# A change to a kernel

A Trainium2 kernel in raw Bass. Each change is traced through the code before it is run; then its result is given, and at the end why.

## The inputs

From the reference program:

~~~python
kernel_name = 'mk_adaln_d1_jaxref_r8_900f2b'
~~~

The reference program's inputs, by name, type and shape:

~~~text
L0_attn_x: float32 [8, 512, 128]
L0_attn_W_in: float32 [384, 128]
L0_attn_W_zxbcdt: float32 [772, 128]
L0_attn_conv_w: float32 [512, 4]
L0_attn_conv_b: float32 [512]
L0_attn_dt_bias: float32 [4]
L0_attn_A_log: float32 [4]
L0_attn_D_param: float32 [4]
L0_attn_norm_pre_w: float32 [128]
L0_attn_norm_gated_w: float32 [256]
L0_attn_W_out: float32 [128, 256]
L0_ffn_w_router: float32 [128, 8]
L0_ffn_w1: float32 [8, 128, 512]
L0_ffn_b1: float32 [8, 512]
L0_ffn_w2: float32 [8, 512, 128]
L0_ffn_b2: float32 [8, 128]
L0_c: float32 [8, 128]
L0_wmod: float32 [128, 768]
~~~

## The kernel

This version passes the check below. Parts that the changes do not touch are left out, as marked.

~~~python
import numpy as np
import concourse.bass as bass
from concourse import mybir
from contextlib import ExitStack
P = 128
F32 = mybir.dt.float32
ALU = mybir.AluOpType
ACT = mybir.ActivationFunctionType
AX = mybir.AxisListType.X
EPS = 1e-5
BIG = 1.0e30
WHOLE = 12582912.0
TOPK = 2
I32, U32 = mybir.dt.int32, mybir.dt.uint32
def wait(eng, sem, value):
    if isinstance(value, int) and value <= 0:
        return
    eng.wait_ge(sem, value)
def slots(eng, n, lag, body):
    for s in range(lag):
        body(s)
    with eng.Fori(lag, n) as s:
        body(s)
    for s in range(n, n + lag):
        body(s)
def few_slots(n, ahead, lag, body):
    for s in range(-ahead, n + lag):
        body(s, s % 2)
def inside(i, n):
    return not isinstance(i, int) or 0 <= i < n
def build(nc, x, W_in, W_z, conv_w, conv_b, dt_bias, A_log, D_param, norm_pre_w, norm_gated_w, W_out,
          w_router, w1, b1, w2, b2, c_in, wmod, consts, out):
    NB, T, D = x.shape
    NC = T // P
    NT = NB * NC
    NX = norm_gated_w.shape[0] // P
    DI = NX * P
    NH = A_log.shape[0]
    HD = DI // NH
    NBLK = NX + 2
    KC = conv_w.shape[1]
    NE, _, HID = w1.shape
    NK = HID // P
    XB0, DT0 = DI, DI + NBLK * P
    assert D == P and T == 512
    NTOK = NB * T
    RING = 32
    AHEAD = 26
    FLY = 8
    EARLY_TILES = 2
    READ = 8
    TK = NT + NE - 1
    TILES = TOPK * TK
    TKP = (TK + READ - 1) // READ * READ
    ROW = 3 * P + 4
    C = layout(NB, NC, NE, TK)
    row_d = nc.dram_tensor("token_rows", [NTOK, 3 * P], F32, kind="Internal").ap()
    sum_d = nc.dram_tensor("half_summed_rows", [TK * P, ROW], F32, kind="Internal").ap()
    mod_d = nc.dram_tensor("modulation_rows", [4, NB, P], F32, kind="Internal").ap()
    with ExitStack() as ctx:
        def sb(name, shape, dt=F32):
            return ctx.enter_context(nc.sbuf_tensor(name, shape, dt))
        def pb(name, shape, dt=F32):
            return ctx.enter_context(nc.psum_tensor(name, shape, dt))
        def sem(name):
            return ctx.enter_context(nc.semaphore(name))
        x_sb = sb("x_sb", [P, NB, NC, P])
# ... lines 68 to 73 left out
        ident, triS, triI = cst[:, 0:P], cst[:, P:2 * P], cst[:, 2 * P:3 * P]
# ... lines 75 to 78 left out
        NR = NE * NK + NBLK + NX + 1 + NB
# ... lines 80 to 92 left out
        modrow = sb("modrow", [NB, 4, P])
# ... lines 94 to 97 left out
        mod = sb("mod", [P, 6, NB])
        gsign = sb("gsign", [NB, 2, P])
        gabs = sb("gabs", [NB, 2, P])
        gaB = sb("gaB", [P, NB, P])
        woB = sb("woB", [P, NB, NX, P])
        gbB = sb("gbB", [P, NB, P])
# ... lines 104 to 106 left out
        rstd = sb("rstd", [P, NT])
        nmr = sb("nmr", [P, NT])
# ... lines 109 to 112 left out
        big = sb("big", [P, 8, T])
        t1, t2, sq, rb = (big[:, i, :] for i in range(4, 8))
        hq = sb("hq", [P, 2, 2, T])
        xbcT = sb("xbcT", [P, 2, NBLK, T])
# ... lines 117 to 143 left out
        ms = sb("ms", [P, 2, 1])
        rg = sb("rg", [P, 2, 1])
        nhalf = sb("nhalf", [P, 1])
        xh2 = [big[:, 2 * i:2 * i + 2, :].rearrange("p b t -> p (b t)") for i in range(2)]
        xm = [big[:, 4 + 2 * i:6 + 2 * i, :].rearrange("p b t -> p (b t)") for i in range(2)]
        h2T = M4
        shB, scB = (xbcT[:, 0, 2 * i:2 * i + 2, :].rearrange("p k (a d) -> p (k a) d", d=P) for i in range(2))
        NP = 2 * NC
        NA = NT * NE
        def part(i, n):
            return hold[:, i:i + n]
        eq, rest, place, where = (part(i * NA, NA).rearrange("p (a e) -> p a e", e=NE) for i in range(4))
# ... lines 156 to 163 left out
        NV = 3
# ... lines 165 to 196 left out
        bank = [pb(f"bank{i}", [P, 512]) for i in range(8)]
        s_cst, s_wts, s_moe = sem("constants_loaded"), sem("weights_loaded"), sem("moe_weights_loaded")
        s_x = [sem(f"x_loaded_{b}") for b in range(NB)]
        s_cst2 = sem("tables_loaded")
        s_one, s_pre, s_prd, s_pra = sem("memsets_done"), sem("prep_pe"), sem("prep_dve"), sem("prep_act")
# ... lines 202 to 204 left out
        s_st, s_stc, s_rs, s_rl2 = sem("stats_part"), sem("stats_done"), sem("rstd_ready"), sem("rstf_step")
# ... lines 206 to 219 left out
        b_sd, b_S, b_Y, b_yo, b_yd, b_ys, b_yz, b_ss = (sem("b_sdec"), sem("b_state"), sem("b_Y"), sem("b_yo"), sem("b_yd"),
                                                        sem("b_ysum"), sem("b_yz"), sem("b_ss"))
        b_ms, b_rg, b_yT, b_yTe, b_O, b_x2 = (sem("b_ms"), sem("b_rg"), sem("b_yT"), sem("b_yT_evac"), sem("b_out"),
                                              sem("b_x2"))
        s_link = sem("softplus_link")
        s_mr2 = sem("mod_rows_product")
        s_mr, s_md, s_mb = sem("mod_rows"), sem("mod_rows_stored"), sem("mod_rows_spread")
        c_nm, c_xh, c_sx, c_xm, c_T, c_ev, c_lg = (sem("c_offsets"), sem("c_normalised"), sem("c_scaled"), sem("c_shifted"),
                                                   sem("c_transposed"), sem("c_columns"), sem("c_logits"))
        c_h2 = [sem(f"c_rows_stored_{g}") for g in range(NB // 2)]
        s_xr, s_gr, s_bl, s_blank = sem("x_rows_stored"), sem("gate_rows_stored"), sem("blank_rows_stored"), sem("blank_ready")
        c_link, c_exi, c_exp = sem("c_link"), sem("c_exp_in"), sem("c_exp")
        c_nv = sem("c_normalised_too")
# ... lines 233 to 241 left out
        HALF = NT * NH // 2
        dt_bank = (5, 6)
        def half(ap, g):
            return ap[:, g * HALF:(g + 1) * HALF]
        def flat(ap):
            return ap[:, :, :].rearrange("p a h -> p (a h)")
        def first_at(b, c, chunk_no):
            return isinstance(b, int) and NC * b + c == chunk_no
        block = ctx.enter_context(nc.Block())
        LAG_Y, LAG_T, LAG_O = 2, 3, 4
        CONV0, CONV1, CONV_T, CONV2 = -7, -6, -5, -4
        def at(b, par, c, lag):
            db, cc = (c - lag) // NC, (c - lag) % NC
            b2 = b + db
            if not inside(b2, NB):
                return None
            return NC * b2 + cc, b2, (par + db) % 2, cc
        EARLY = NBLK
        def late(i):
            return None if i is None or (isinstance(i[0], int) and i[0] < EARLY) else i
        def run_b(slot, drain):
            def batch(b, par):
                for c in range(NC):
                    slot(b, par, c)
# ... lines 266 to 275 left out
        def phase_b(eng, slot, drain):
            for batch in run_b(slot, drain):
                with eng.Fori(1, NB // 2 - 1) as j:
                    batch(2 * j, 0)
                    batch(2 * j + 1, 1)
        def lane(first, i):
            return first + i if 0 <= i < TK else None
        def landed(eng, sems, g):
            if g >= 0:
                eng.wait_ge(sems[g % FLY], 16 * (g // FLY + 1))
        def by_head(ap):
            return ap.rearrange("p (h q) -> p h q", h=NH)
        def per_head(ap, n):
            return ap.unsqueeze(2).broadcast_to([P, NH, n])
        def tokens(ap, b):
            return ap[:, bass.ds(b, 1), :].rearrange("p b t -> p (b t)")
        def chunk(ap, k):
            return ap[:, :, :, :].rearrange("p b c d -> p (b c) d")[:, bass.ds(k, 1), :].rearrange("p a d -> p (a d)")
        @block.sync
        def _(sp):
            for dst, src in ((cst[:, 0:3 * P], consts[:, 0:3 * P]), (rows[R_B1:R_CB, :], b1.rearrange("e (k p) -> (e k) p", p=P)),
# ... lines 297 to 299 left out
                             (rows[R_C:NR, :], c_in)):
                sp.dma_start(dst, src).then_inc(s_cst, 16)
            def x_load(b):
                sp.dma_start(x_sb[:, b, :, :], x[b, :, :].rearrange("(c p) d -> p c d", p=P)).then_inc(s_x[b], 16)
            for b in range(2):
                x_load(b)
# ... lines 306 to 308 left out
                x_load(b)
            sp.dma_start(cst[:, rope.stop:], consts[:, rope.stop:]).then_inc(s_ids, 16)
            sp.wait_ge(s_mr, 1)
            sp.dma_start(mod_d.rearrange("i b d -> b i d"), modrow[:, :, :]).then_inc(s_md, 16)
            sp.wait_ge(s_md, 16)
            for dst, i in ((gaB, 2), (gbB, 3)):
                sp.dma_start(dst[:, :, :], mod_d[i:i + 1, :, :].broadcast_to([P, NB, P])).then_inc(s_gB, 16)
            sp.wait_ge(s_x[NB - 1], 16)
            sp.dma_start(wr[:, 0:NE], w_router).then_inc(s_moe, 16)
            sp.dma_start(wall[:, :, 0:HID], w1.rearrange("e d h -> d e h")).then_inc(s_moe, 16)
            for k in range(NK):
                sp.dma_start(wall[:, :, W2 + k * P:W2 + (k + 1) * P], w2[:, k * P:(k + 1) * P, :].rearrange("e p d -> p e d")
                             ).then_inc(s_moe, 16)
            sp.dma_start(wall[:, :, WB2:], b2.rearrange("(a e) d -> a e d", a=1).broadcast_to([P, NE, P])).then_inc(s_moe, 16)
            def blanks(first, last):
                sp.dma_start(sum_d[first * P:last * P, :].rearrange("(n p) d -> p n d", p=P),
                             blank[:, :].unsqueeze(1).broadcast_to([P, last - first, ROW])).then_inc(s_bl, 16)
            sp.wait_ge(s_blank, 2)
            blanks(0, TK // 2)
            def fetch(b, par):
                wait(sp, b_z, NC * (b - 1))
                sp.dma_start(hq[:, par, 0, :], tokens(hT, b)).then_inc(s_hq[par], 16)
            def x_rows(b):
                sp.wait_ge(b_x2, NC * (b + 1))
                sp.dma_start(row_d[bass.ds(b * T, T), P:2 * P].rearrange("(c p) d -> p c d", p=P),
                             x_sb[:, bass.ds(b, 1), :, :].rearrange("p b c d -> p (b c) d")).then_inc(s_xr, 16)
            for par in range(2):
                sp.wait_ge(a_h, par + 1)
                fetch(par, par)
            sp.wait_ge(s_gB, 32)
            for b in range(NB):
                sp.dma_start(row_d[b * T:(b + 1) * T, 2 * P:3 * P].rearrange("(c p) d -> p c d", p=P),
                             gbB[:, b:b + 1, :].broadcast_to([P, NC, P])).then_inc(s_gr, 16)
            blanks(TK // 2, TK)
            sp.wait_ge(a_h, NB)
            with sp.Fori(1, NB // 2) as j:
                for par in range(2):
                    fetch(2 * j + par, par)
                    x_rows(2 * j + par - 2)
            sp.wait_ge(b_Y, NC * (NB - 1))
            for i, dst in enumerate((shB, scB)):
                sp.dma_start(dst, mod_d[i:i + 1, :, :].broadcast_to([P, NB, P])).then_inc(s_mb, 16)
            for b in (NB - 2, NB - 1):
                x_rows(b)
            for g in range(NB // 2):
                sp.wait_ge(c_xm, 2 * g + 2)
                for i in range(2):
                    b = 2 * g + i
                    sp.dma_start(row_d[b * T:(b + 1) * T, 0:P].rearrange("(c p) d -> p c d", p=P),
                                 xm[g % 2][:, i * T:(i + 1) * T].rearrange("p (c d) -> p c d", d=P)).then_inc(c_h2[g], 16)
            sp.wait_ge(t_tab, 1)
            for n in range(TK):
                e = sp.value_load(t_exp[0:1, n:n + 1], min_val=0, max_val=NE - 1)
# ... lines 362 to 374 left out
        def _(act):
# ... lines 376 to 378 left out
            for dst, src in ((small[:, 0:NH], dt_bias.rearrange("(a h) -> a h", a=1)),
# ... lines 380 to 383 left out
                             (cw[:, :, :], conv_w.rearrange("(k p) t -> p k t", p=P))):
                act.dma_start(dst, src).then_inc(s_wts, 16)
            act.wait_ge(s_prd, 1)
            nc.scalar.activation(siluc[:, 0, :], cols[:, R_C:NR], ACT.Exp, scale=-1.0).then_inc(s_pra, 1)
            act.wait_ge(s_one, 1)
            def rstds(n, part):
                act.wait_ge(s_stc, n)
                nc.scalar.activation(lnv[:, part], mv[:, 1, part], ACT.Ln, bias=eps[:, 0:1]).then_inc(s_rl2, 1)
                act.wait_ge(s_rl2, n)
                nc.scalar.activation(rstd[:, part], lnv[:, part], ACT.Exp, scale=-0.5).then_inc(s_rs, 1)
            rstds(1, slice(0, NT // 2))
            def conv_first(n, j, o):
                act.wait_ge(b_cv, n + 1)
                wait(act, b_cs, n - 3)
                nc.scalar.activation(acc[j], o[:, :], ACT.Identity, scale=cwh[:, j, KC - 1:KC],
                                     bias=cbh[:, j:j + 1]).then_inc(b_acc, 1)
            def dt_exp(g):
                act.wait_ge(s_dv, 5 * g + 2)
                nc.scalar.activation(half(dts[:, 2, :], g), half(dts[:, 1, :], g), ACT.Exp, scale=-1.0).then_inc(s_da, 1)
            def dt_ln(g):
                act.wait_ge(s_dv, 5 * g + 3)
                nc.scalar.activation(half(dts[:, 4, :], g), half(dts[:, 3, :], g), ACT.Ln).then_inc(s_da, 1)
            def dt_decays(g):
                act.wait_ge(s_dp, g + 1)
                nc.scalar.activation(dec[:, :, g * HALF:(g + 1) * HALF], bank[dt_bank[g]][:, 0:3 * HALF].rearrange(
                    "p (i n) -> p i n", i=3), ACT.Exp).then_inc(s_da, 1)
# ... lines 410 to 455 left out
            def slot(b, par, c):
# ... lines 457 to 473 left out
                if i := at(b, par, c, 0):
# ... lines 475 to 477 left out
                    wait(act, b_St, k - 3)
                    nc.scalar.activation(xB[:, cc, :], bank[2][:, 0:DI + P], ACT.Copy).then_inc(b_Te, 1)
                if i := at(b, par, c, LAG_T):
                    k, _, _, cc = i
                    act.wait_ge(b_yT, k + 1)
                    wait(act, b_O, k - 1)
                    nc.scalar.activation(ynT[:, cc % 2, :], bank[6][:, 0:DI], ACT.Copy).then_inc(b_yTe, 1)
                    wait(act, b_ms, k - 1)
                    nc.scalar.activation(junk[:, :], yz[:, cc % 2, :], ACT.Square, scale=float(DI) ** -0.5,
# ... lines 487 to 495 left out
                if i := at(b, par, c, -1):
                    k, _, _, cc = i
                    wait(act, b_L, k - 1)
                    for h in range(NH):
                        ins = nc.scalar.activation(rhsL[cc % 2][:, h * P:(h + 1) * P], triI, ACT.Copy,
                                                   scale=dtA[:, bass.ds(k, 1), h])
                    ins.then_inc(b_rl, 1)
                if i := at(b, par, c, CONV_T):
                    n, _, _, j = i
# ... lines 505 to 507 left out
                if i := late(at(b, par, c, CONV0)):
                    conv_first(i[0], i[3], bank[i[3] % 2])
            act.wait_ge(s_dv, 4)
            def normalised(b):
                g, i = b // 2, b % 2
                act.wait_ge(c_nm, 1 if b < NB - 2 else 2)
                wait(act, c_sx, b - 3)
                for c in range(NC // 2):
                    k = NC * b + c
                    ins = nc.scalar.activation(xh2[g % 2][:, i * T + c * P:i * T + (c + 1) * P], x_sb[:, b, c, :], ACT.Identity,
                                               scale=rstd[:, k:k + 1], bias=nmr[:, k:k + 1])
                ins.then_inc(c_xh, 1)
            def columns(b):
                act.wait_ge(c_T, b + 1)
                wait(act, c_lg, b - 1)
                nc.scalar.activation(h2T[b % 2][:, :], bank[b % 2][:, :], ACT.Copy).then_inc(c_ev, 1)
            def drain(i):
                if i == 0:
                    act.preload_act_table_set("natural_log_exp_and_others")
                if i == 1:
                    rstds(3, slice(0, NT - NP))
                if i >= 2:
                    normalised(i - 2)
            phase_b(act, slot, drain)
            normalised(3)
            rstds(4, slice(NT - NP, NT))
            columns(0)
            normalised(4)
            columns(1)
            normalised(5)
            columns(2)
            normalised(6)
            columns(3)
            normalised(7)
            for b in range(4, NB):
                columns(b)
            act.wait_ge(c_exi, 2)
            nc.scalar.activation(ex, ex, ACT.Exp).then_inc(c_exp, 1)
            act.preload_act_table(ACT.Gelu_apprx_tanh)
            def gelus(first, i):
                if (n := lane(first, i + 1)) is not None:
                    act.wait_ge(e_T, n + 1)
                    wait(act, e_h, n - 1)
                    nc.scalar.activation(xtT[:, n % 2, :], bank[2 + n % 2][:, 0:P], ACT.Copy).then_inc(e_Te, 1)
                if (g := lane(first, i)) is not None:
                    act.wait_ge(e_h, g + 1)
                    wait(act, e_o, g - 1)
                    for k in range(NK):
                        ins = nc.scalar.activation(gT[g % 2][:, k * P:(k + 1) * P], bank[g % 2][:, k * P:(k + 1) * P],
                                                   ACT.Gelu_apprx_tanh, bias=wc[:, g % 3, WB1 + k:WB1 + k + 1])
                    ins.then_inc(e_g, 1)
            for first in (0, TK):
                for i in range(-1, TK):
# ... lines 561 to 647 left out
            def gather(t):
                landed(pool, e_sc, t - RING)
                landed(pool, e_ld, t - FLY)
                nc.gpsimd.indirect_dma_start(xt[t % RING][:, 0:3 * P], None, row_d,
                                             bass.IndirectOffsetOnAxis(src_ix[:, t:t + 1], 0)).then_inc(e_ld[t % FLY], 16)
# ... lines 653 to 670 left out
        def _(dve):
            def stats(b):
                dve.wait_ge(s_x[b], 16)
                for c in range(NC):
                    ins = nc.vector.bn_stats(st6[:, NC * b + c, :], x_sb[:, b, c, :])
                ins.then_inc(s_st, 1)
            def mean_var(n, part, counted):
                dve.wait_ge(s_st, counted)
                me, mo, qe, qo = (st6[:, part, i] for i in (1, 4, 2, 5))
                mean, var, diff, q = (mv[:, i, part] for i in range(4))
                nc.vector.tensor_tensor(mean, me, mo, ALU.add)
                nc.vector.tensor_tensor(diff, me, mo, ALU.subtract)
                nc.vector.tensor_tensor(q, qe, qo, ALU.add).then_inc(s_ag, 1)
                dve.wait_ge(s_ag, 2 * n - 1)
                nc.vector.tensor_scalar(mean, mean, 0.5, None, ALU.mult)
                nc.vector.scalar_tensor_tensor(out=diff, in0=diff, scalar=0.25, in1=diff, op0=ALU.mult, op1=ALU.mult
                                               ).then_inc(s_ag, 1)
                dve.wait_ge(s_ag, 2 * n)
                nc.vector.scalar_tensor_tensor(out=var, in0=q, scalar=1.0 / P, in1=diff, op0=ALU.mult, op1=ALU.add
                                               ).then_inc(s_stc, 1)
                dve.wait_ge(s_stc, n)
            def offsets(n, part, ready):
                dve.wait_ge(s_rs, n)
                nc.vector.scalar_tensor_tensor(out=nmr[:, part], in0=mv[:, 0, part], scalar=-1.0, in1=rstd[:, part],
                                               op0=ALU.mult, op1=ALU.mult).then_inc(ready, 1)
# ... lines 696 to 718 left out
            mean_var(1, slice(0, NT // 2), NB // 2)
            def modulation_rows():
                dve.wait_ge(s_mr2, 1)
                raw = bank[6][0:NB, 0:4 * P].rearrange("p (a d) -> p a d", d=P)
                nc.vector.tensor_copy(modrow[:, 0, :], raw[:, 1, :])
                nc.vector.tensor_scalar(modrow[:, 1, :], raw[:, 2, :], 1.0, None, ALU.add)
                nc.vector.tensor_copy(modrow[:, 2, :], raw[:, 0, :])
                nc.vector.tensor_copy(modrow[:, 3, :], raw[:, 3, :]).then_inc(s_prd, 1)
                dve.wait_ge(s_prd, 7)
                g = modrow[:, 2:4, :]
# ... lines 729 to 733 left out
                dve.wait_ge(s_prd, 9)
                nc.vector.tensor_tensor(g, gabs[:, :, :], gsign[:, :, :], ALU.mult).then_inc(s_mr, 1)
                dve.wait_ge(s_mr, 1)
                nc.vector.sem_inc(s_prd, 1)
            def projection_weights():
                dve.wait_ge(s_pre, 4)
                npw = cols[:, R_NP:R_NP + 1]
                nc.vector.tensor_scalar(wzT[:, 0:DI], bank[3][:, 0:DI], npw, 0.5, ALU.mult, ALU.mult)
                nc.vector.tensor_scalar(wzT[:, DI:4 * P], bank[3][:, DI:4 * P], npw, None, ALU.mult)
                nc.vector.tensor_scalar(wzT[:, 4 * P:DT0], bank[4][:, 0:DT0 - 4 * P], npw, None, ALU.mult)
                nc.vector.tensor_scalar(wdt[:, :], bank[4][:, DT0 - 4 * P:DT0 - 4 * P + NH], npw, None, ALU.mult).then_inc(s_prd, 1)
                nc.vector.tensor_copy(hb[:, :], bank[5][:, 4 * P - 3 * NH:4 * P]).then_inc(s_prd, 1)
                for k in range(NX):
                    ins = nc.vector.tensor_scalar(woT[:, k, :], bank[7][:, k * P:(k + 1) * P], cols[:, R_NG + k:R_NG + k + 1], None,
                                                  ALU.mult)
                ins.then_inc(s_prd, 1)
            def gate_columns():
                dve.wait_ge(s_pre, 5)
                nc.vector.tensor_copy(mod[:, 2, :], bank[7][:, 2 * P:2 * P + NB]).then_inc(s_prd, 1)
            def conv_weights():
                dve.wait_ge(s_pra, 2)
                nc.vector.tensor_scalar(negA[:, :], negA[:, :], -1.0, None, ALU.mult)
                nc.vector.tensor_scalar(cwh[:, :, :], cw[:, :, :], 0.5, None, ALU.mult)
                nc.vector.tensor_scalar(cbh[:, :], cols[:, R_CB:R_NG], 0.5, None, ALU.mult).then_inc(s_prd, 1)
            def normalise(b, xh):
                for c in range(NC if b == 0 else NC - 1):
                    k = NC * b + c
                    ins = nc.vector.tensor_scalar(xh[:, c * P:(c + 1) * P], x_sb[:, b, c, :], mv[:, 0, k:k + 1],
                                                  rstd[:, k:k + 1], ALU.subtract, ALU.mult)
                return ins
            def conv_taps(n, j, o):
                dve.wait_ge(b_acc, n + 1)
                for t in range(1, KC):
                    ins = nc.vector.scalar_tensor_tensor(out=acc[j][:, t:T], in0=o[:, 0:T - t],
                                                         scalar=cwh[:, j, KC - 1 - t:KC - t], in1=acc[j][:, t:T],
                                                         op0=ALU.mult, op1=ALU.add)
                    if t < KC - 1:
                        ins.then_inc(b_tap, 1)
                        dve.wait_ge(b_tap, (KC - 2) * n + t)
                ins.then_inc(b_tp, 1)
            chain = [0]
            def link(ins):
                chain[0] += 1
                ins.then_inc(s_link, 1)
                dve.wait_ge(s_link, chain[0])
            def dt_head(g):
                dve.wait_ge(a_d, NB // 2 * (g + 1))
                v, av = half(dts[:, 0, :], g), half(dts[:, 1, :], g)
                nc.vector.tensor_tensor(v.rearrange("p (a h) -> p a h", h=NH),
                                        bank[dt_bank[g]][:, 3 * P:3 * P + HALF].rearrange("p (a h) -> p a h", h=NH),
                                        hb[:, 0:NH].unsqueeze(1).broadcast_to([P, NT // 2, NH]), ALU.add).then_inc(s_dv, 1)
                dve.wait_ge(s_dv, 5 * g + 1)
                nc.vector.scalar_tensor_tensor(out=av, in0=v, scalar=-1.0, in1=v, op0=ALU.mult, op1=ALU.max).then_inc(s_dv, 1)
            def dt_poly(g):
                u, w, tmp = half(dts[:, 2, :], g), half(dts[:, 3, :], g), half(dts[:, 5, :], g)
                dve.wait_ge(s_da, 3 * g + 1)
                nc.vector.tensor_scalar(w, u, 1.0, None, ALU.add).then_inc(s_dv, 1)
                link(nc.vector.tensor_scalar(tmp, u, -0.25, 1.0 / 3, ALU.mult, ALU.add))
                link(nc.vector.tensor_tensor(tmp, tmp, u, ALU.mult))
                link(nc.vector.tensor_scalar(tmp, tmp, -1.0, 0.5, ALU.mult, ALU.add))
                link(nc.vector.tensor_tensor(tmp, tmp, u, ALU.mult))
                link(nc.vector.tensor_scalar(tmp, tmp, -1.0, 1.0, ALU.mult, ALU.add))
                link(nc.vector.tensor_tensor(tmp, tmp, u, ALU.mult))
            def dt_tail(g):
                v, u, lw, tmp = (half(dts[:, i, :], g) for i in (0, 2, 4, 5))
                dve.wait_ge(s_da, 3 * g + 2)
                link(nc.vector.tensor_tensor(lw, lw, tmp, ALU.subtract))
                link(nc.vector.scalar_tensor_tensor(out=lw, in0=u, scalar=1.0 / 64, in1=lw, op0=ALU.is_ge, op1=ALU.mult))
                link(nc.vector.tensor_tensor(tmp, tmp, lw, ALU.add))
                link(nc.vector.scalar_tensor_tensor(out=half(flat(dt_), g), in0=v, scalar=0.0, in1=tmp, op0=ALU.max, op1=ALU.add))
                if g == 0:
                    dve.wait_ge(s_prd, 15)
                some = slice(g * NT // 2, (g + 1) * NT // 2)
                nc.vector.tensor_tensor(dtA[:, some, :], dt_[:, some, :], negA[:, :].unsqueeze(1).broadcast_to([P, NT // 2, NH]),
                                        ALU.mult).then_inc(s_dv, 1)
            def dt_end(g):
                dve.wait_ge(s_da, 3 * g + 3)
                nc.vector.tensor_tensor(half(flat(dtdec), g), half(flat(dt_), g), half(dec[:, 0, :], g), ALU.mult).then_inc(s_dv, 1)
# ... lines 812 to 857 left out
            def slot(b, par, c):
# ... lines 859 to 880 left out
                if i := at(b, par, c, LAG_Y):
                    k, kb, _, cc = i
                    dve.wait_ge(b_Y, k + 1)
                    wait(dve, b_ys, k)
                    dve.wait_ge(b_xD, k + 1)
# ... lines 886 to 910 left out
                if i := at(b, par, c, LAG_O + 1):
                    k, _, _, cc = i
                    dve.wait_ge(b_x2, k + 1)
                    nc.vector.bn_stats(st6[:, bass.ds(k, 1), :].rearrange("p a m -> p (a m)"),
                                       chunk(x_sb, k)).then_inc(s_st, 1)
            def spread(ap, b):
                return ap[:, b:b + 1, :].broadcast_to([P, NC, P])
            def normal(b):
                g, i = b // 2, b % 2
                dve.wait_ge(c_nm, 1 if b < NB - 2 else 2)
                for c in range(NC // 2, NC):
                    k = NC * b + c
                    ins = nc.vector.tensor_scalar(xh2[g % 2][:, i * T + c * P:i * T + (c + 1) * P], x_sb[:, b, c, :],
                                                  mv[:, 0, k:k + 1], rstd[:, k:k + 1], ALU.subtract, ALU.mult)
                ins.then_inc(c_nv, 1)
            def scale(b):
                g, part = b // 2, slice(b % 2 * T, (b % 2 + 1) * T)
                dve.wait_ge(c_xh, b + 1)
                dve.wait_ge(c_nv, b + 1)
                wait(dve, c_T, b - 3)
                if g > 1:
                    dve.wait_ge(c_h2[g - 2], 32)
                nc.vector.tensor_tensor(xm[g % 2][:, part].rearrange("p (c d) -> p c d", d=P),
                                        xh2[g % 2][:, part].rearrange("p (c d) -> p c d", d=P), spread(scB, b), ALU.mult
                                        ).then_inc(c_sx, 1)
            def shift(b):
                rows_ = xm[b // 2 % 2][:, b % 2 * T:(b % 2 + 1) * T].rearrange("p (c d) -> p c d", d=P)
                dve.wait_ge(c_sx, b + 1)
                nc.vector.tensor_tensor(rows_, rows_, spread(shB, b), ALU.add).then_inc(c_xm, 1)
            def drain(i):
                if i == 0:
                    mean_var(3, slice(0, NT - NP), NB + NT - NP)
                if i == 2:
                    offsets(3, slice(0, NT - NP), c_nm)
                    normal(0)
                if i == 3:
                    dve.wait_ge(s_mb, 32)
                    normal(1)
                    scale(0)
                if i == 4:
                    normal(2)
                    scale(1)
                    shift(0)
            phase_b(dve, slot, drain)
            mean_var(4, slice(NT - NP, NT), NB + NT)
            normal(3)
            scale(2)
            shift(1)
            offsets(4, slice(NT - NP, NT), c_nm)
            for b in range(4, NB):
                normal(b)
                scale(b - 1)
                shift(b - 2)
            scale(NB - 1)
            shift(NB - 2)
            shift(NB - 1)
            nlink = [0]
            def link(ins):
                nlink[0] += 1
                ins.then_inc(c_link, 1)
                return nlink[0]
            def after(n):
                dve.wait_ge(c_link, n)
            def bc(a):
                return a.unsqueeze(2).broadcast_to([P, a.shape[1], NE])
            def per_expert(a, n):
                return a.unsqueeze(1).broadcast_to([P, n, NE])
            lg = bank[2][:, 0:NA].rearrange("p (a e) -> p a e", e=NE)
            def first_max(src, k):
                after(link(nc.vector.tensor_reduce(top[:, k, :], src, AX, ALU.max)))
            def first_of(src, k):
                after(link(nc.vector.tensor_tensor(eq, src, bc(top[:, k, :]), ALU.is_equal)))
                after(link(nc.vector.tensor_tensor(eq, eq, per_expert(desc[:, :], NT), ALU.mult)))
                after(link(nc.vector.tensor_reduce(pick[:, :], eq, AX, ALU.max)))
                nc.vector.tensor_tensor(oh[:, k, :, :], eq, bc(pick[:, :]), ALU.is_equal).then_inc(c_oh, 1)
            def counts(k):
                dve.wait_ge(c_cnt, k + 1)
                nc.vector.tensor_copy(count[:, k, :], bank[4 + 2 * k][:, 0:NA]).then_inc(c_cb, 1)
# ... lines 989 to 1002 left out
            def experts_of(k):
                after(link(nc.vector.scalar_tensor_tensor(out=ends_e[:, k, :], in0=first_e[:, k, :], scalar=1.0 / P,
                                                          in1=tiles_e[:, k, :], op0=ALU.mult, op1=ALU.add)))
                after(link(nc.vector.tensor_tensor(spans, bc(cst[:, C["tile"]]), per_expert(ends_e[:, k, :], TK), ALU.is_ge)))
                after(link(nc.vector.tensor_reduce(in_tile[:, :], spans, AX, ALU.add)))
                nc.vector.tensor_scalar(t_exp[:, k * TKP:k * TKP + TK], in_tile[0:1, :], float(NE - 1), None, ALU.min
                                        ).then_inc(t_tab, 1)
# ... lines 1010 to 1044 left out
            def expert_weights(n):
                k, i = n // TK, n % TK
                if i % READ == 0:
                    dve.load(chosen, t_exp[0:1, k * TKP + i:k * TKP + i + READ])
                e = dve.snap(chosen[i % READ], min_val=0, max_val=NE - 1)
                wait(dve, e_o, n - 2)
                wait(dve, e_b, n - 2)
                some = slice(HID if n < TK else 0, WW)
                nc.vector.tensor_copy(wc[:, n % 3, some], wall[:, bass.ds(e, 1), some].rearrange("p e w -> p (e w)")).then_inc(e_w, 1)
# ... lines 1054 to 1098 left out
        def _(pe):
            pe.wait_ge(s_cst, 16 * 6)
            nc.tensor.transpose(bank[0][:, 0:NR], rows[0:NR, :], ident[0:NR, 0:NR]).then_inc(s_pre, 1)
            def keep_busy(n):
                for _ in range(n):
                    nc.tensor.matmul(bank[1][:, 0:P], ident, ident, start=True, stop=True)
# ... lines 1105 to 1107 left out
            for j in range(2):
                mm = nc.tensor.matmul(bank[5][:, j * NB:(j + 1) * NB], wmod_sb[:, j * P:(j + 1) * P], siluc[:, 1, :],
                                      start=True, stop=True)
            mm.then_inc(s_pre, 1)
            pe.wait_ge(s_win, 16)
            nc.tensor.transpose(bank[2][:, 0:P], win[:, :], ident).then_inc(s_pre, 1)
            nc.tensor.matmul(bank[6][0:NB, 0:4 * P], siluc[:, 1, :], wmod_sb[:, 2 * P:6 * P], start=True, stop=True
                             ).then_inc(s_mr2, 1)
# ... lines 1116 to 1122 left out
            pe.wait_ge(s_prd, 5)
            nc.tensor.matmul(bank[5][:, 4 * P - 3 * NH:4 * P], ones[0:1, :], small[:, :], start=True, stop=True).then_inc(s_pre, 1)
            def conv_proj(n, b, j, o, free):
                wait(pe, b_tp, free)
                nc.tensor.matmul(o[:, :], wzT[:, XB0 + j * P:XB0 + (j + 1) * P], tokens(hT, b),
                                 start=True, stop=True).then_inc(b_cv, 1)
            def decay_sums(g):
                pe.wait_ge(s_dv, 5 * g + 4)
                o = bank[dt_bank[g]]
                for i, m in enumerate((triS, triI, ones[:, :])):
                    mm = nc.tensor.matmul(o[:, i * HALF:(i + 1) * HALF], m, half(flat(dtA), g), start=True, stop=True)
                mm.then_inc(s_dp, 1)
            def phase_a(s, par):
# ... lines 1136 to 1142 left out
                if s == 1:
                    pe.wait_ge(s_mr, 1)
                    pe.wait_ge(s_prd, 13)
                    nc.tensor.transpose(bank[7][:, 2 * P:2 * P + NB], modrow[:, 2, :], ident[0:NB, 0:NB]).then_inc(s_pre, 1)
                if inside(s - 1, NB):
                    pe.wait_ge(a_ev, s)
                    wait(pe, a_t1, s - 1)
# ... lines 1150 to 1184 left out
            def slot(b, par, c):
# ... lines 1186 to 1246 left out
                if i := at(b, par, c, LAG_O):
                    k, kb, kpar, cc = i
                    nxt = at(b, par, c, LAG_T)
                    pe.wait_ge(b_yTe, k + 2 if nxt else k + 1)
                    if not nxt:
                        wait(pe, b_x2, k)
# ... lines 1253 to 1255 left out
                                              start=(i == 0), stop=(i == NX - 1))
                    mm.then_inc(b_O, 1)
            def turn(b):
                pe.wait_ge(c_xm, b + 1)
                wait(pe, c_ev, b - 1)
                for c in range(NC):
                    mm = nc.tensor.transpose(bank[b % 2][:, c * P:(c + 1) * P],
                                             xm[b // 2 % 2][:, b % 2 * T + c * P:b % 2 * T + (c + 1) * P], ident)
                mm.then_inc(c_T, 1)
            def logits(b):
                pe.wait_ge(c_ev, b + 1)
                for c in range(NC):
                    k = NC * b + c
                    mm = nc.tensor.matmul(bank[2][:, k * NE:k * NE + P], h2T[b % 2][:, c * P:(c + 1) * P], wr[:, :],
                                          start=True, stop=True)
                mm.then_inc(c_lg, 1)
            phase_b(pe, slot, lambda i: None)
            pe.wait_ge(s_moe, 16 * 7)
            for b in range(NB + 1):
                if b < NB:
                    turn(b)
                if b > 0:
                    logits(b - 1)
            def count_up(k):
                pe.wait_ge(c_oh, k + 1)
                one = oh[:, k, :, :].rearrange("p a e -> p (a e)")
                for j in range(2):
                    mm = nc.tensor.matmul(bank[4 + 2 * k][:, j * P:(j + 1) * P], one[:, j * P:(j + 1) * P], ones[:, :],
                                          start=True, stop=True)
                mm.then_inc(c_cnt, 1)
                ranks, same = bank[3 + 4 * k], cst[:, C["same"]]
                nc.tensor.matmul(ranks[:, 0:NA], triI, one, start=True, stop=False)
                pe.wait_ge(c_cb, k + 1)
                z = C["zero"].start
                nc.tensor.matmul(ranks[:, 0:NA], count[:, k, 0:P], cst[:, z + P:z + 3 * P], start=False, stop=False)
                nc.tensor.matmul(ranks[:, 0:NA], count[:, k, P:2 * P], cst[:, z:z + 2 * P], start=False, stop=True)
                for j in range(2):
                    mm = nc.tensor.matmul(ranks[:, NA:NA + NE], count[:, k, j * P:(j + 1) * P], same[:, 0:NE],
                                          start=(j == 0), stop=(j == 1))
                mm.then_inc(c_rk, 1)
# ... lines 1296 to 1303 left out
            def value_table():
                for i in range(NT):
                    if i % 8 == 0:
                        pe.wait_ge(t_val, i // 8 + 1)
                    mm = nc.tensor.matmul(bank[6][:, 0:NV * TK], isplace[:, i, :], valued[i // 8][:, i % 8, :, :].rearrange(
                        "p v n -> p (v n)"), start=(i == 0), stop=(i == NT - 1))
                mm.then_inc(t_mm2, 1)
            def experts(first, i):
                if (n := lane(first, i + 1)) is not None:
                    landed(pe, e_l2 if first else e_ld, n - first)
                    wait(pe, e_Te, n - 1)
                    nc.tensor.transpose(bank[2 + n % 2][:, 0:P], xt[n % RING][:, 0:P], ident).then_inc(e_T, 1)
                if (n := lane(first, i)) is not None:
                    pe.wait_ge(e_Te, n + 1)
# ... lines 1318 to 1338 left out
INPUTS = ["x", "W_in", "W_z", "conv_w", "conv_b", "dt_bias", "A_log", "D_param", "norm_pre_w", "norm_gated_w", "W_out",
          "w_router", "w1", "b1", "w2", "b2", "c_in", "wmod"]
NAMES = {"x": "L0_attn_x", "W_in": "L0_attn_W_in", "W_z": "L0_attn_W_zxbcdt", "conv_w": "L0_attn_conv_w",
# ... lines 1342 to 1345 left out
def layout(NB, NC, NE, TK):
    T, parts, at = NC * P, {}, 3 * P
    for name, n in (("cos", T), ("sin", T), ("ids", NB * NC), ("lane", P), ("tile", TK), ("nobody", 1),
                    ("zero", P), ("before", P), ("same", P), ("upto", NE * NE)):
        parts[name] = slice(at, at + n)
        at += n
    parts["all"] = slice(0, at)
    return parts
def constants(NB, T, NE):
    NT, NC = NB * T // P, T // P
    TK = NT + NE - 1
# ... lines 1357 to 1359 left out
    cos = np.tile(np.cos(ang), (P // 4, 1))
    sin = np.tile(np.concatenate([-np.sin(ang), np.sin(ang)]), (P // 8, 1))
    e = np.arange(NE)
    def rows(a):
        return np.broadcast_to(a, (P, a.shape[-1]))
# ... lines 1365 to 1372 left out
def kernel(**inputs):
    import concourse.bacc as bacc
    from concourse.bass_utils import run_bass_kernel_spmd
    nc = bacc.Bacc("TRN2", target_bir_lowering=False, num_devices=1)
    arrays = {n: np.ascontiguousarray(inputs[NAMES[n]]) for n in INPUTS}
    arrays["consts"] = constants(*arrays["x"].shape[:2], arrays["w1"].shape[0])
    args = {n: nc.dram_tensor(n, a.shape, mybir.dt.from_np(a.dtype), kind="ExternalInput").ap() for n, a in arrays.items()}
    out = nc.dram_tensor("out", arrays["x"].shape, F32, kind="ExternalOutput").ap()
    build(nc, out=out, **args)
    r = run_bass_kernel_spmd(nc, [arrays], core_ids=[0])
    return r.results[0]["out"]
~~~

## The check

Each version is built for the chip and then run in the instruction-level simulator with its race detector on. The run must end, and the outputs must be finite and agree with the reference within bounds. A version can fail by a data race, a semaphore race, a deadlock, NaN or inf, wrong values, a read of memory that it has not written, or a refusal by the build. The simulator fills memory that was never written with NaN and refuses most reads of bytes that still belong to an earlier tile.

## Change 1, to the kernel above

~~~diff
--- before.py
+++ after.py
@@ -56,7 +56,7 @@
     C = layout(NB, NC, NE, TK)
     row_d = nc.dram_tensor("token_rows", [NTOK, 3 * P], F32, kind="Internal").ap()
     sum_d = nc.dram_tensor("half_summed_rows", [TK * P, ROW], F32, kind="Internal").ap()
-    mod_d = nc.dram_tensor("modulation_rows", [4, NB, P], F32, kind="Internal").ap()
+    mod_d = nc.dram_tensor("gate_rows", [2, NB, P], F32, kind="Internal").ap()
     with ExitStack() as ctx:
         def sb(name, shape, dt=F32):
             return ctx.enter_context(nc.sbuf_tensor(name, shape, dt))
@@ -144,10 +144,9 @@
         ms = sb("ms", [P, 2, 1])
         rg = sb("rg", [P, 2, 1])
         nhalf = sb("nhalf", [P, 1])
-        xh2 = [big[:, 2 * i:2 * i + 2, :].rearrange("p b t -> p (b t)") for i in range(2)]
-        xm = [big[:, 4 + 2 * i:6 + 2 * i, :].rearrange("p b t -> p (b t)") for i in range(2)]
+        xh2 = [big[:, i, :] for i in range(4)]
+        xm = [big[:, 4 + i, :] for i in range(4)]
         h2T = M4
-        shB, scB = (xbcT[:, 0, 2 * i:2 * i + 2, :].rearrange("p k (a d) -> p (k a) d", d=P) for i in range(2))
         NP = 2 * NC
         NA = NT * NE
         def part(i, n):
@@ -223,9 +222,9 @@
                                               sem("b_x2"))
         s_link = sem("softplus_link")
         s_mr2 = sem("mod_rows_product")
-        s_mr, s_md, s_mb = sem("mod_rows"), sem("mod_rows_stored"), sem("mod_rows_spread")
-        c_nm, c_xh, c_sx, c_xm, c_T, c_ev, c_lg = (sem("c_offsets"), sem("c_normalised"), sem("c_scaled"), sem("c_shifted"),
-                                                   sem("c_transposed"), sem("c_columns"), sem("c_logits"))
+        s_mr, s_md = sem("mod_rows"), sem("mod_rows_stored")
+        c_xm, c_T, c_ev, c_lg, c_bk = (sem("c_rows"), sem("c_transposed"), sem("c_columns"), sem("c_logits"),
+                                       sem("c_turned_back"))
         c_h2 = [sem(f"c_rows_stored_{g}") for g in range(NB // 2)]
         s_xr, s_gr, s_bl, s_blank = sem("x_rows_stored"), sem("gate_rows_stored"), sem("blank_rows_stored"), sem("blank_ready")
         c_link, c_exi, c_exp = sem("c_link"), sem("c_exp_in"), sem("c_exp")
@@ -309,9 +308,9 @@
                 x_load(b)
             sp.dma_start(cst[:, rope.stop:], consts[:, rope.stop:]).then_inc(s_ids, 16)
             sp.wait_ge(s_mr, 1)
-            sp.dma_start(mod_d.rearrange("i b d -> b i d"), modrow[:, :, :]).then_inc(s_md, 16)
+            sp.dma_start(mod_d.rearrange("i b d -> b i d"), modrow[:, 2:4, :]).then_inc(s_md, 16)
             sp.wait_ge(s_md, 16)
-            for dst, i in ((gaB, 2), (gbB, 3)):
+            for dst, i in ((gaB, 0), (gbB, 1)):
                 sp.dma_start(dst[:, :, :], mod_d[i:i + 1, :, :].broadcast_to([P, NB, P])).then_inc(s_gB, 16)
             sp.wait_ge(s_x[NB - 1], 16)
             sp.dma_start(wr[:, 0:NE], w_router).then_inc(s_moe, 16)
@@ -345,17 +344,12 @@
                 for par in range(2):
                     fetch(2 * j + par, par)
                     x_rows(2 * j + par - 2)
-            sp.wait_ge(b_Y, NC * (NB - 1))
-            for i, dst in enumerate((shB, scB)):
-                sp.dma_start(dst, mod_d[i:i + 1, :, :].broadcast_to([P, NB, P])).then_inc(s_mb, 16)
             for b in (NB - 2, NB - 1):
                 x_rows(b)
-            for g in range(NB // 2):
-                sp.wait_ge(c_xm, 2 * g + 2)
-                for i in range(2):
-                    b = 2 * g + i
-                    sp.dma_start(row_d[b * T:(b + 1) * T, 0:P].rearrange("(c p) d -> p c d", p=P),
-                                 xm[g % 2][:, i * T:(i + 1) * T].rearrange("p (c d) -> p c d", d=P)).then_inc(c_h2[g], 16)
+            for b in range(NB):
+                sp.wait_ge(c_xm, b + 1)
+                sp.dma_start(row_d[b * T:(b + 1) * T, 0:P].rearrange("(c p) d -> p c d", p=P),
+                             xm[b % 4].rearrange("p (c d) -> p c d", d=P)).then_inc(c_h2[b // 2], 16)
             sp.wait_ge(t_tab, 1)
             for n in range(TK):
                 e = sp.value_load(t_exp[0:1, n:n + 1], min_val=0, max_val=NE - 1)
@@ -508,39 +502,32 @@
                 if i := late(at(b, par, c, CONV0)):
                     conv_first(i[0], i[3], bank[i[3] % 2])
             act.wait_ge(s_dv, 4)
-            def normalised(b):
-                g, i = b // 2, b % 2
-                act.wait_ge(c_nm, 1 if b < NB - 2 else 2)
-                wait(act, c_sx, b - 3)
-                for c in range(NC // 2):
-                    k = NC * b + c
-                    ins = nc.scalar.activation(xh2[g % 2][:, i * T + c * P:i * T + (c + 1) * P], x_sb[:, b, c, :], ACT.Identity,
-                                               scale=rstd[:, k:k + 1], bias=nmr[:, k:k + 1])
-                ins.then_inc(c_xh, 1)
             def columns(b):
                 act.wait_ge(c_T, b + 1)
-                wait(act, c_lg, b - 1)
-                nc.scalar.activation(h2T[b % 2][:, :], bank[b % 2][:, :], ACT.Copy).then_inc(c_ev, 1)
+                wait(act, c_bk, b - 1)
+                nc.scalar.activation(h2T[b % 2][:, :], bank[b % 2][:, :], ACT.Identity, scale=mod[:, 4, b:b + 1],
+                                     bias=mod[:, 3, b:b + 1]).then_inc(c_ev, 1)
+            def turned_rows(b):
+                act.wait_ge(c_bk, b + 1)
+                if b > 3:
+                    act.wait_ge(c_h2[(b - 4) // 2], 32)
+                nc.scalar.activation(xm[b % 4], bank[3 + 4 * (b % 2)][:, :], ACT.Copy).then_inc(c_xm, 1)
             def drain(i):
                 if i == 0:
                     act.preload_act_table_set("natural_log_exp_and_others")
                 if i == 1:
                     rstds(3, slice(0, NT - NP))
-                if i >= 2:
-                    normalised(i - 2)
+                if i >= 3:
+                    columns(i - 3)
             phase_b(act, slot, drain)
-            normalised(3)
+            turned_rows(0)
+            columns(2)
             rstds(4, slice(NT - NP, NT))
-            columns(0)
-            normalised(4)
-            columns(1)
-            normalised(5)
-            columns(2)
-            normalised(6)
-            columns(3)
-            normalised(7)
-            for b in range(4, NB):
+            for b in range(3, NB):
+                turned_rows(b - 2)
                 columns(b)
+            turned_rows(NB - 2)
+            turned_rows(NB - 1)
             act.wait_ge(c_exi, 2)
             nc.scalar.activation(ex, ex, ACT.Exp).then_inc(c_exp, 1)
             act.preload_act_table(ACT.Gelu_apprx_tanh)
@@ -749,7 +736,7 @@
                 ins.then_inc(s_prd, 1)
             def gate_columns():
                 dve.wait_ge(s_pre, 5)
-                nc.vector.tensor_copy(mod[:, 2, :], bank[7][:, 2 * P:2 * P + NB]).then_inc(s_prd, 1)
+                nc.vector.tensor_copy(mod[:, 2:5, :], bank[7][:, 2 * P:2 * P + 3 * NB].rearrange("p (i b) -> p i b", b=NB)).then_inc(s_prd, 1)
             def conv_weights():
                 dve.wait_ge(s_pra, 2)
                 nc.vector.tensor_scalar(negA[:, :], negA[:, :], -1.0, None, ALU.mult)
@@ -913,57 +900,26 @@
                     dve.wait_ge(b_x2, k + 1)
                     nc.vector.bn_stats(st6[:, bass.ds(k, 1), :].rearrange("p a m -> p (a m)"),
                                        chunk(x_sb, k)).then_inc(s_st, 1)
-            def spread(ap, b):
-                return ap[:, b:b + 1, :].broadcast_to([P, NC, P])
             def normal(b):
-                g, i = b // 2, b % 2
-                dve.wait_ge(c_nm, 1 if b < NB - 2 else 2)
-                for c in range(NC // 2, NC):
+                dve.wait_ge(s_rs, 3 if b < NB - 2 else 4)
+                wait(dve, c_T, b - 3)
+                for c in range(NC):
                     k = NC * b + c
-                    ins = nc.vector.tensor_scalar(xh2[g % 2][:, i * T + c * P:i * T + (c + 1) * P], x_sb[:, b, c, :],
+                    ins = nc.vector.tensor_scalar(xh2[b % 4][:, c * P:(c + 1) * P], x_sb[:, b, c, :],
                                                   mv[:, 0, k:k + 1], rstd[:, k:k + 1], ALU.subtract, ALU.mult)
                 ins.then_inc(c_nv, 1)
-            def scale(b):
-                g, part = b // 2, slice(b % 2 * T, (b % 2 + 1) * T)
-                dve.wait_ge(c_xh, b + 1)
-                dve.wait_ge(c_nv, b + 1)
-                wait(dve, c_T, b - 3)
-                if g > 1:
-                    dve.wait_ge(c_h2[g - 2], 32)
-                nc.vector.tensor_tensor(xm[g % 2][:, part].rearrange("p (c d) -> p c d", d=P),
-                                        xh2[g % 2][:, part].rearrange("p (c d) -> p c d", d=P), spread(scB, b), ALU.mult
-                                        ).then_inc(c_sx, 1)
-            def shift(b):
-                rows_ = xm[b // 2 % 2][:, b % 2 * T:(b % 2 + 1) * T].rearrange("p (c d) -> p c d", d=P)
-                dve.wait_ge(c_sx, b + 1)
-                nc.vector.tensor_tensor(rows_, rows_, spread(shB, b), ALU.add).then_inc(c_xm, 1)
             def drain(i):
                 if i == 0:
                     mean_var(3, slice(0, NT - NP), NB + NT - NP)
+                if i == 1:
+                    normal(0)
                 if i == 2:
-                    offsets(3, slice(0, NT - NP), c_nm)
-                    normal(0)
-                if i == 3:
-                    dve.wait_ge(s_mb, 32)
                     normal(1)
-                    scale(0)
-                if i == 4:
                     normal(2)
-                    scale(1)
-                    shift(0)
             phase_b(dve, slot, drain)
             mean_var(4, slice(NT - NP, NT), NB + NT)
-            normal(3)
-            scale(2)
-            shift(1)
-            offsets(4, slice(NT - NP, NT), c_nm)
-            for b in range(4, NB):
+            for b in range(3, NB):
                 normal(b)
-                scale(b - 1)
-                shift(b - 2)
-            scale(NB - 1)
-            shift(NB - 2)
-            shift(NB - 1)
             nlink = [0]
             def link(ins):
                 nlink[0] += 1
@@ -1143,7 +1099,10 @@
                 if s == 1:
                     pe.wait_ge(s_mr, 1)
                     pe.wait_ge(s_prd, 13)
-                    nc.tensor.transpose(bank[7][:, 2 * P:2 * P + NB], modrow[:, 2, :], ident[0:NB, 0:NB]).then_inc(s_pre, 1)
+                    for i, r in enumerate((2, 0, 1)):
+                        mm = nc.tensor.transpose(bank[7][:, 2 * P + i * NB:2 * P + (i + 1) * NB], modrow[:, r, :],
+                                                 ident[0:NB, 0:NB])
+                    mm.then_inc(s_pre, 1)
                 if inside(s - 1, NB):
                     pe.wait_ge(a_ev, s)
                     wait(pe, a_t1, s - 1)
@@ -1256,11 +1215,10 @@
                                               start=(i == 0), stop=(i == NX - 1))
                     mm.then_inc(b_O, 1)
             def turn(b):
-                pe.wait_ge(c_xm, b + 1)
+                pe.wait_ge(c_nv, b + 1)
                 wait(pe, c_ev, b - 1)
                 for c in range(NC):
-                    mm = nc.tensor.transpose(bank[b % 2][:, c * P:(c + 1) * P],
-                                             xm[b // 2 % 2][:, b % 2 * T + c * P:b % 2 * T + (c + 1) * P], ident)
+                    mm = nc.tensor.transpose(bank[b % 2][:, c * P:(c + 1) * P], xh2[b % 4][:, c * P:(c + 1) * P], ident)
                 mm.then_inc(c_T, 1)
             def logits(b):
                 pe.wait_ge(c_ev, b + 1)
@@ -1269,13 +1227,26 @@
                     mm = nc.tensor.matmul(bank[2][:, k * NE:k * NE + P], h2T[b % 2][:, c * P:(c + 1) * P], wr[:, :],
                                           start=True, stop=True)
                 mm.then_inc(c_lg, 1)
-            phase_b(pe, slot, lambda i: None)
-            pe.wait_ge(s_moe, 16 * 7)
-            for b in range(NB + 1):
-                if b < NB:
-                    turn(b)
-                if b > 0:
-                    logits(b - 1)
+            def turn_back(b):
+                wait(pe, c_xm, b - 1)
+                for c in range(NC):
+                    mm = nc.tensor.transpose(bank[3 + 4 * (b % 2)][:, c * P:(c + 1) * P], h2T[b % 2][:, c * P:(c + 1) * P], ident)
+                mm.then_inc(c_bk, 1)
+            def drain(i):
+                if i == 1:
+                    pe.wait_ge(s_moe, 16 * 7)
+                if i >= 2:
+                    turn(i - 2)
+            phase_b(pe, slot, drain)
+            for b in range(NB - 2):
+                logits(b)
+                if b:
+                    turn(b + 2)
+                turn_back(b)
+            logits(NB - 2)
+            logits(NB - 1)
+            turn_back(NB - 2)
+            turn_back(NB - 1)
             def count_up(k):
                 pe.wait_ge(c_oh, k + 1)
                 one = oh[:, k, :, :].rearrange("p a e -> p (a e)")
@@ -1284,6 +1255,7 @@
                                           start=True, stop=True)
                 mm.then_inc(c_cnt, 1)
                 ranks, same = bank[3 + 4 * k], cst[:, C["same"]]
+                pe.wait_ge(c_xm, NB - 1 + k)
                 nc.tensor.matmul(ranks[:, 0:NA], triI, one, start=True, stop=False)
                 pe.wait_ge(c_cb, k + 1)
                 z = C["zero"].start
~~~

### Trace

1. Hunks in order.
- `mod_d` shrinks to `[2, NB, P]`.
- `xh2` and `xm` become four views each, `big[:, 0..3]` and `big[:, 4..7]`; `shB`/`scB` go.
- Semaphores `s_mb`, `c_nm`, `c_xh`, `c_sx` go and `c_bk` is new.
- SP stores only `modrow[:, 2:4, :]`, reads indices 0 and 1, drops the spread loads, and stores rows per batch.
- ACT loses `normalised`, `columns` applies scale and bias, and `turned_rows` is new.
- `gate_columns` copies `mod[:, 2:5]`.
- DVE keeps only `normal`, over all four chunks.
- PE makes three modulation transposes in bank 7, `turn` reads `xh2`, `turn_back` writes banks 3 and 7, and turns start in the drain.
- `count_up` gains a wait on `c_xm`.

2. Sizes. T=512 gives NC=4. The old `normalised(7)` as last batch gives NB=8, so NT=32 and NP=8. Two 128-column halves of `one` give NA=256 and NE=8. The old ACT drain ran `normalised(i-2)` and then `normalised(3)`, so drains are i=0..4.

3. Modulation store. `mod_d.rearrange("i b d -> b i d")` is [8,2,128] and `modrow[:, 2:4, :]` is [8,2,128]. Row 2 (gate a) lands at index 0 and goes to `gaB`; row 3 lands at 1 and goes to `gbB`. `sp.wait_ge(s_md, 16)` still separates store from load. The shapes and the meaning agree.

4. Modulation columns. The loop `for i, r in enumerate((2, 0, 1))` writes bank 7 columns 256:264, 264:272 and 272:280, each from a [8,128] source with `ident[0:NB, 0:NB]`. `mod[:, 2:5]` takes them as [P,3,8]: slot 2 gate, slot 3 row 0, slot 4 row 1. Row 1 carries the `+1.0`. `columns` uses `scale=mod[:, 4, ...]` and `bias=mod[:, 3, ...]`, which is (1+scale)·x + shift. Are rows 0 and 1 written before the transposes? They precede `dve.wait_ge(s_prd, 7)` and then `s_mr`, on which PE waits. Whether unseen lines use mod slots 3 or 4, or bank 7 columns 264:280, cannot be told from the printed text. The count on `s_prd` is still one.

5. Does ACT see `mod` in order? DVE writes it in `gate_columns` and later increments `c_nv`; PE waits `c_nv` in `turn` and increments `c_T`; ACT waits `c_T`. The chain closes it.

6. `normal`. normal(0) at DVE drain 1 waits `s_rs >= 3`. That comes from `rstds(3, ...)` at ACT drain 1, fed by mean_var(3) at DVE drain 0. Part 3 covers chunks 0..23, that is b=0..5; b=6 and 7 wait for 4. Can DVE drain 1 and ACT drain 1 block each other? ACT there needs only work of DVE's slots up to 1, which stand before or beside the same drain call; `run_b` is left out, but the same placement on both engines gives no cycle. DVE reads `mv` after `dve.wait_ge(s_stc, n)` inside mean_var.

7. Reuse of `xh2[b % 4]`. normal(4) writes big 0 after `c_T >= 1` (turn(0) done); normal(7) waits for 4. normal(3) has value 0 and touches the fresh slot 3. Correct distance.

8. Banks 0 and 1 during the drain. turn(0) runs at PE drain 2, with `c_nv >= 1` from DVE drain 1. The convolutions that use these banks lie at lags -7 to -4, and `conv_taps` are earlier on DVE, so their readers are behind. turn(2) waits `c_ev >= 1`, so bank 0 has been read by columns(0). turn(7) waits for 6, which is columns(5), bank 1.

9. `h2T = M4` is now written inside the drain by columns(0) at ACT drain 3. Could a last phase-b matmul still read M4? columns(0) waits `c_T >= 1`, incremented by a transpose after all PE work of earlier slots, and the Trainium skill's TensorE page states that matmuls complete in program order. DVE's Y work for chunk 31 sits at LAG_Y=2, drain 1, so the Y matmuls were issued by then. The slot body itself is partly left out.

10. Reuse of `h2T`. columns(b) waits `c_bk >= b-1`, i.e. turn_back(b-2), which PE issues after logits(b-2). For b=2 that is turn_back(0); for b=7, value 6, turn_back(5). Both readers are covered by the later one.

11. Banks 3 and 7 in `turn_back`. turn_back(0) follows turn(2), which needs `c_nv >= 3` (DVE through drain 2) and logits(0), which needs ACT's drain 3. The printed late read at lag 4 belongs to the output product; its waits pair it with the bank-6 evacuation, although its bank line is left out. turn_back(1) to bank 7 follows turn(3), whose `c_nv >= 4` comes after DVE's whole phase b. turn_back(2) waits `c_xm >= 1`, so turned_rows(0) has read bank 3; turn_back(7) waits for 6, turned_rows(5), bank 7.

12. Does the added wait in `count_up` fit? k=0 writes bank 3 after `c_xm >= 7`, turned_rows(6). k=1 writes bank 7 after 8, turned_rows(7). Exact, and this matters because the PSUM page of the Trainium skill makes a simultaneous PE write and ACT read of one bank an error.

13. Deadlock walk.
- PE: L0, TB0, L1, T3, TB1, L2, T4, TB2, ... L5, T7, TB5, L6, L7, TB6, TB7.
- ACT: R0, C2, rstds4, R1, C3, R2, C4, R3, C5, R4, C6, R5, C7, R6, R7.
- First trip: TB0 needs nothing; R0 needs TB0; C2 needs T2 and TB0; L2 needs C2.
- Middle: TB3 needs R1, C5 needs T5 and TB3, L5 needs C5. T6 needs normal(6), which needs `s_rs >= 4` from rstds4, already after C2.
- Last: R5 needs TB5, TB5 needs R3; C7 needs T7 and TB5; L7 needs C7; TB6 needs R4; R6 needs TB6.
- In the drain, turn(2) at PE 4 needs columns(0) at ACT 3, which needs turn(0) at PE 2.
No cycle appears. The turns are 0,1,2 in the drain and 3..7 in the loop, eight in all.

14. Row stores. SP waits `c_xm >= b+1` and reads `xm[b % 4]`. turned_rows(4) waits `c_h2[0] >= 32`, both stores of batches 0 and 1, whose rows came from turned_rows(0) and (1). The full sum means both DMAs landed, as the DMA page requires; no intermediate count is used. Each `c_h2[g]` still ends at 32. x_rows(7) in front waits only for `b_x2`.

15. A new lateness: `c_lg` reaches 8 before turn_back(7) reads `h2T[1]` and before ACT writes `xm[3]`. Does printed routing code touch these? DVE works in `hold`, `top`, `oh` and `count`; where these views lie is left out. `xm` reuse already had to respect the DMA reads counted by `c_h2`. No printed line collides.

16. Legality and values. ACT takes [P,1] scale and bias with a PSUM input; PE output goes to PSUM; fp32 transposes with `ident` return the same rows. Identity and Copy need no expensive table. Bank 2 logits end at column 248+128=376. `s_moe` at 112 is satisfied by loads SP issues early.

17. Weighing: no printed line breaks. The riskiest new access is PE writing banks 3 and 7 around the row copies, closed by `wait(pe, c_xm, b - 1)` and `pe.wait_ge(c_xm, NB - 1 + k)`. What remains is aliasing in omitted lines on `M4` or `mod`. The version should pass.

Verdict before the run: it passes the check (chance of passing: 79 in 100).

### Result

The version passed the check. It also gave the right result on a Trainium2 chip.

## Why change 1 passed

A near version failed with a data race:

~~~text
PsumBankConflict: PSUM bank conflict (core 0): PE WRITE(bank3) and the earlier Activation READ(bank3) both use PSUM bank 3, partitions 0-31, and nothing orders them: the earlier instruction is Activation instruction #543 and engine PE is only synchronized with Activation instructions through #542.
Prior Instruction I-2225 : ACT Activation wait:S[c_rows_stored_1]>=32 out=[dt.float32@big_set+3072:[[4096, 128], [1, 512]]] in=[dt.float32@bank3_set:[[512, 128], [1, 512]], 0, 1, 0] func=ActivationFunctionType.Copy  update:S[c_rows]++1
[cut]
~~~

From that version to this one:

~~~diff
--- before.py
+++ after.py
@@ -1256,4 +1256,5 @@
                 mm.then_inc(c_cnt, 1)
                 ranks, same = bank[3 + 4 * k], cst[:, C["same"]]
+                pe.wait_ge(c_xm, NB - 1 + k)
                 nc.tensor.matmul(ranks[:, 0:NA], triI, one, start=True, stop=False)
                 pe.wait_ge(c_cb, k + 1)
~~~

The easiest place to break is the handover of banks 3 and 7. `turn_back` and `turned_rows` now use `bank[3 + 4 * (b % 2)]`, and `count_up` writes its ranks to `bank[3 + 4 * k]`.

Without the added wait, PE's last wait on `c_xm` is in turn_back(7), for 6, which is turned_rows(5). Its last wait on `c_ev`, in logits(7), is for 8. ACT issues turned_rows(5), columns(7), turned_rows(6), so PE knows ACT only through columns(7). `c_oh` depends on the logits, not on the row copies.

The near version's message fits. The reader waits for `c_rows_stored_1` >= 32, writes at `big` + 3072 = 6 x 512, which is `xm[2]`, and reads bank 3. That is turned_rows(6), Activation #543; #542 is likely columns(7). The PE writer is not printed; it is likely the first `ranks` matmul of count_up(0).

The line `pe.wait_ge(c_xm, NB - 1 + k)` asks for 7 at k=0 and 8 at k=1, exactly turned_rows(6) on bank 3 and turned_rows(7) on bank 7. The bank rule comes from the message and from the Trainium skill's PSUM page, where a TensorE write beside a ScalarE read in one bank and quadrant is an error. Earlier reuse is held by `wait(pe, c_xm, b - 1)`.

The trace in hindsight. Step 12 decided it: 7 and 8 match the last readers of banks 3 and 7, and step 17 ranked this access as the riskiest. Steps 11 and 13 supply the reuse distance and the ACT order, and both recount correctly.

Steps 4, 9, 11 and 15 rested partly on left-out lines: other users of `mod` and of bank 7 columns 264:280, the aliasing of `M4`, earlier users of banks 3 and 7, and the routing views. The passing simulator run reports no fault there on these inputs, and the chip run gave the right result; neither prints those lines.

To carry over. When a change gives PSUM banks a new reader on another engine, find the next phase that writes those banks and check that its wait counts the last read of each bank, not just the reads that the reuse distance inside the loop covers.
